# A change to a kernel

A Trainium2 kernel in Tile for eight cores. Each change is traced through the code before it is run; then its result is given, and at the end why.

## The inputs

From the reference program:

~~~python
kernel_name = 'mk_decoder_preln_d1_seqx_r4_c11409'
~~~

The reference program's inputs, by name, type and shape, before any split over the cores:

~~~text
x: bfloat16 [8, 256, 256]
ctx_768: bfloat16 [8, 256, 192]
L0_attn_W_qkvb: bfloat16 [256, 3088]
L0_attn_W_o: bfloat16 [1024, 256]
L0_attn_ln_g: bfloat16 [256]
L0_attn_ln_b: bfloat16 [256]
L0_xattn_Wq: bfloat16 [256, 1024]
L0_xattn_Wk: bfloat16 [192, 1024]
L0_xattn_Wv: bfloat16 [192, 1024]
L0_xattn_Wout: bfloat16 [1024, 256]
L0_xattn_bout: bfloat16 [256]
L0_ffn_router_w: bfloat16 [256, 8]
L0_ffn_w1: bfloat16 [8, 256, 1024]
L0_ffn_w2: bfloat16 [8, 1024, 256]
~~~

## The kernel

This version passes the check below.

~~~python
import numpy as np
from concourse import mybir
import concourse.bass as bass
BF = mybir.dt.bfloat16
F32 = mybir.dt.float32
U32 = mybir.dt.uint32
AF = mybir.ActivationFunctionType
OP = mybir.AluOpType
AX = mybir.AxisListType
MESH = ("core_a", "core_b", "hbm")
GROUPS = [list(range(8))]
def input_shard_spec():
    return {
        "L0_xattn_Wq": (None, MESH),
        "L0_xattn_Wk": (None, MESH),
        "L0_xattn_Wv": (None, MESH),
        "L0_ffn_w1": (MESH, None, None),
        "L0_ffn_w2": (MESH, None, None),
    }
def _consts():
    import ml_dtypes
    p = np.arange(128)
    t, b = p // 16, p % 16
    same_b = b[:, None] == b[None, :]
    strict = same_b & (t[:, None] < t[None, :])
    incl = same_b & (t[:, None] <= t[None, :])
    same_t = t[:, None] == t[None, :]
    l1 = same_t & (b[:, None] < b[None, :])
    u = t[:, None] < t[None, :]
    blk = np.zeros((128, 2))
    blk[:64, 0] = 1
    blk[64:, 1] = 1
    iota = np.broadcast_to(np.arange(1, 257), (128, 256))
    cb = np.concatenate([np.eye(128), -1.0 * strict, incl, blk, l1, u, same_t, np.ones((128, 128)), iota], axis=1)
    cf = np.concatenate([
        np.eye(128), np.ones((128, 128)),
        np.broadcast_to(np.arange(8), (128, 8)),
        1 + p[:, None] + 128 * np.arange(16)[None, :],
        np.broadcast_to(256.0 * np.arange(8) + 1, (128, 8)),
    ], axis=1)
    spread = np.zeros((8, 4, 2, 64))
    for h in range(8):
        spread[h, h // 2, h % 2] = 1
    own = np.zeros((8, 128, 256), np.float32)
    for c in range(8):
        m = np.zeros((2, 8, 8))
        m[:, :, c] = 1
        own[c, :, :128] = m.reshape(1, 128)
        m = np.zeros((2, 8, 8))
        m[:, c, :] = 1
        own[c, :, 128:] = m.reshape(1, 128)
    return (cb.astype(ml_dtypes.bfloat16), cf.astype(np.float32), own, spread.reshape(8, 512).astype(ml_dtypes.bfloat16))
def kernel(tc, ins, outs):
    nc = tc.nc
    out = outs[0]
    EPS = 1e-5
    GAP_LN = 9
    LAG = 2
    SM = 1.5 / float(np.sqrt(128.0))
    KN2 = (60.0 / (16.0 * SM)) ** 2
    cb_np, cf_np, own_np, cs_np = _consts()
    cb_d = nc.inline_tensor(cb_np)
    cf_d = nc.inline_tensor(cf_np)
    own_d = nc.inline_tensor(own_np)
    cs_d = nc.inline_tensor(cs_np)
    pid_a = nc.sync.partition_id()
    import contextlib
    import itertools
    with contextlib.ExitStack() as es:
        P = lambda name, bufs=1: es.enter_context(tc.sbuf_pool(name=name, bufs=bufs))
        wp = P("weights")
        st = P("state")
        tmp = P("tmp", 2)
        tmp3 = P("tmp3", 4)
        tmp1 = P("tmp1", 1)
        psS = es.enter_context(tc.psum_pool(name="psS", bufs=3))
        psO = es.enter_context(tc.psum_pool(name="psO", bufs=3))
        psM = es.enter_context(tc.psum_pool(name="psM", bufs=2))
        cur = {"p": "s"}
        def M(name, dt=F32, n=512, tag=None):
            tag = tag or cur["p"]
            pool = {"s": psS, "o": psO, "m": psM}[tag]
            return pool.tile([128, n], dt, name=name, tag=tag)
        zero = wp.tile([128, 512], BF, name="zero")
        nc.vector.memset(zero[:], 0.0)
        ones1 = wp.tile([1, 512], BF, name="ones1")
        nc.vector.memset(ones1[:], 1.0)
        neg1 = wp.tile([128, 1], F32, name="neg1")
        nc.vector.memset(neg1[:], -1.0)
        xt = [st.tile([128, 256], BF, name=f"xt{g}") for g in range(2)]
        def load_x(g):
            src = ins["x"][:, 128 * g:128 * g + 128, :].rearrange("t (b r) d -> t b r d", r=8)
            nc.sync.dma_start(out=xt[g][:], in_=src[:, :, bass.ds(pid_a, 1), :].rearrange("t b o d -> t (b o) d"))
        load_x(0)
        idt = wp.tile([128, 128], BF, name="idt")
        nc.scalar.dma_start(out=idt[:], in_=cb_d[:, 0:128])
        wqkv = [wp.tile([128, 2, 1544], BF, name=f"wqkv{hf}") for hf in range(2)]
        wsrc = ins["L0_attn_W_qkvb"].rearrange("(k p) n -> p k n", p=128)
        cm = wp.tile([128, 258], BF, name="cm")
        ctx = wp.tile([128, 16, 192], BF, name="ctx")
        csrc = ins["ctx_768"].rearrange("b s c -> (b s) c").rearrange("(p j) c -> p j c", j=16)
        for hf in range(2):
            for k in range(2):
                nc.sync.dma_start(out=wqkv[hf][:, k, :], in_=wsrc[:, k, 1544 * hf:1544 * hf + 1544])
            if hf == 0:
                nc.sync.dma_start(out=cm[:], in_=cb_d[:, 128:386])
        nc.sync.dma_start(out=ctx[:], in_=csrc)
        load_x(1)
        cb = wp.tile([128, 768], BF, name="cb")
        nc.sync.dma_start(out=cb[:], in_=cb_d[:, 386:1154])
        cf = wp.tile([128, 288], F32, name="cf")
        nc.sync.dma_start(out=cf[:], in_=cf_d[:, :])
        spread = wp.tile([8, 512], BF, name="spread")
        nc.sync.dma_start(out=spread[:], in_=cs_d[:, :])
        vecs = wp.tile([128, 3, 256], BF, name="vecs")
        for i, nme in enumerate(("L0_attn_ln_g", "L0_attn_ln_b", "L0_xattn_bout")):
            nc.sync.dma_start(out=vecs[:, i], in_=ins[nme].rearrange("(o n) -> o n", o=1).to_broadcast([128, 256]))
        wkv = wp.tile([96, 2, 2, 128], BF, name="wkv")
        for i, nme in enumerate(("L0_xattn_Wk", "L0_xattn_Wv")):
            nc.sync.dma_start(out=wkv[:, :, i], in_=ins[nme].rearrange("(k p) n -> p k n", p=96))
        wo = wp.tile([128, 8, 256], BF, name="wo")
        nc.sync.dma_start(out=wo[:], in_=ins["L0_attn_W_o"].rearrange("(k p) n -> p k n", p=128))
        wq = wp.tile([128, 2, 128], BF, name="wq")
        nc.sync.dma_start(out=wq[:], in_=ins["L0_xattn_Wq"].rearrange("(k p) n -> p k n", p=128))
        wout = wp.tile([128, 8, 256], BF, name="wout")
        nc.sync.dma_start(out=wout[:], in_=ins["L0_xattn_Wout"].rearrange("(k p) n -> p k n", p=128))
        rw = wp.tile([128, 2, 8], BF, name="rw")
        nc.sync.dma_start(out=rw[:], in_=ins["L0_ffn_router_w"].rearrange("(k p) n -> p k n", p=128))
        w1 = wp.tile([128, 2, 1024], BF, name="w1")
        nc.sync.dma_start(out=w1[:], in_=ins["L0_ffn_w1"][0].rearrange("(k p) n -> p k n", p=128))
        w2 = wp.tile([128, 8, 256], BF, name="w2")
        nc.sync.dma_start(out=w2[:], in_=ins["L0_ffn_w2"][0].rearrange("(k p) n -> p k n", p=128))
        own = wp.tile([128, 256], F32, name="own")
        nc.sync.dma_start(out=own[:], in_=own_d[bass.ds(pid_a, 1)].rearrange("o p n -> (o p) n"))
        rwc = wp.tile([128, 2, 8], F32, name="rwc")
        ident = idt[:]
        maskT = cm[:, 0:256]
        blk2 = cm[:, 256:258]
        L1m, Um, STm = cb[:, 0:128], cb[:, 128:256], cb[:, 256:384]
        ones_b = cb[:, 384:512]
        iota = cb[:, 512:768]
        identf = cf[:, 0:128]
        ones_f = cf[:, 128:256]
        iota8 = cf[:, 256:264]
        slotid = cf[:, 264:280]
        mh = wp.tile([128, 1], F32, name="mh")
        nc.gpsimd.memset(mh[:], -0.5)
        mhalf = mh[:]
        def center_router():
            pc = M("prw", tag="o")
            for k in range(2):
                nc.tensor.matmul(pc[:, 0:8], lhsT=ones_b, rhs=rw[:, k, :], start=(k == 0), stop=(k == 1))
            mn = wp.tile([128, 8], F32, name="rwmean")
            nc.vector.tensor_scalar(mn[:], pc[:, 0:8], 1.0 / 256, None, OP.mult)
            nc.vector.tensor_tensor(rwc[:], rw[:], mn[:].unsqueeze(1).to_broadcast([128, 2, 8]), OP.subtract)
        def rstd_of(src, nm):
            s6 = tmp.tile([128, 6], F32, name=f"s6{nm}", tag=f"s6{nm[-1]}")
            nc.vector.bn_stats(s6[:], src)
            mv = tmp.tile([128, 2], F32, name=f"mv{nm}", tag=f"mv{nm[-1]}")
            nc.vector.bn_aggr(mv[:], s6[:])
            ve = tmp.tile([128, 1], F32, name=f"ve{nm}", tag=f"ve{nm[-1]}")
            nc.vector.tensor_scalar(ve[:], mv[:, 1:2], EPS, None, OP.add)
            rs = tmp.tile([128, 1], F32, name=f"rs{nm}", tag=f"rs{nm[-1]}")
            nc.gpsimd.tensor_tensor(rs[:], ve[:], mhalf, OP.pow)
            return mv[:, 0:1], rs[:]
        h32 = [st.tile([128, 256], F32, name=f"h32{g}") for g in range(2)]
        hT = [st.tile([128, 2, 128], BF, name=f"hT{g}") for g in range(2)]
        phi = [[st.tile([128, 8, 128], BF, name=f"phi{g}{hf}") for hf in range(2)] for g in range(2)]
        Y = [[st.tile([128, 512], BF, name=f"Y{g}{hf}") for hf in range(2)] for g in range(2)]
        AT = [st.tile([128, 16, 256], BF, name=f"AT{g}", tag=f"AT{g}") for g in range(2)]
        gam = [[st.tile([128, 8], F32, name=f"gam{g}{hf}") for hf in range(2)] for g in range(2)]
        rmB = [[st.tile([128, 512], BF, name=f"rmB{g}{hf}") for hf in range(2)] for g in range(2)]
        x1 = [st.tile([128, 256], F32, name=f"x1{g}") for g in range(2)]
        x1nT = [st.tile([128, 2, 128], BF, name=f"x1nT{g}") for g in range(2)]
        xall = [st.tile([128, 8, 2, 128], BF, name=f"xall{g}") for g in range(2)]
        w4 = [wqkv[hf][:].rearrange("p k (h c) -> p k h c", c=193) for hf in range(2)]
        wqk = [wp.tile([128, 2, 2, 512], BF, name=f"wqk{hf}") for hf in range(2)]
        def run(gen):
            for _ in gen:
                pass
        def wqk_copy(hf, k, kq, eng):
            off = 64 - 64 * kq
            eng(wqk[hf][:, k, kq, :].rearrange("p (h c) -> p h c", c=64), w4[hf][:, k, :, off:off + 64])
        def transpose_to(dst, src_bf, nm):
            pt = M(f"pt{nm}", BF, 1024)
            for k in range(2):
                nc.tensor.transpose(pt[:, 128 * k:128 * k + 128], src_bf[:, 128 * k:128 * k + 128], ident)
            return nc.vector.tensor_copy(dst[:].rearrange("p k n -> p (k n)"), pt[:, :256])
        def fw_ln(g):
            s6 = tmp.tile([128, 6], F32, name=f"s6a{g}", tag=f"s6{g}")
            nc.vector.bn_stats(s6[:], xt[g][:])
            yield
            mv = tmp.tile([128, 2], F32, name=f"mva{g}", tag=f"mv{g}")
            nc.vector.bn_aggr(mv[:], s6[:])
            yield
            ve = tmp.tile([128, 1], F32, name=f"vea{g}", tag=f"ve{g}")
            nc.vector.tensor_scalar(ve[:], mv[:, 1:2], EPS, None, OP.add)
            rs = tmp.tile([128, 1], F32, name=f"rsa{g}", tag=f"rs{g}")
            nc.gpsimd.tensor_tensor(rs[:], ve[:], mhalf, OP.pow)
            yield
            hb = tmp1.tile([128, 256], BF, name=f"hb{g}", tag=f"hb{g}")
            nc.vector.tensor_scalar(hb[:], xt[g][:], mv[:, 0:1], rs[:], OP.subtract, OP.mult)
            nc.gpsimd.tensor_scalar(h32[g][:], xt[g][:], mv[:, 0:1], rs[:], OP.subtract, OP.mult)
            yield
            transpose_to(hT[g], hb, f"h{g}")
        def fw_front(g, hf, kqs=(0, 1)):
            for kq in kqs:
                pk = M(f"pk{g}{hf}{kq}")
                nc.tensor.matmul(pk[:], lhsT=ones1[:, 0:128], rhs=ones1[:], start=True, stop=True, skip_group_check=True)
                if g == 0:
                    yield
                for jj in range(4):
                    for k in range(2):
                        nc.tensor.matmul(pk[:, 128 * jj:128 * jj + 128], lhsT=wqk[hf][:, k, kq, 128 * jj:128 * jj + 128], rhs=hT[g][:, k, :], start=False, stop=True, skip_group_check=True)
                e1 = tmp.tile([128, 512], F32, name=f"e1{g}{hf}{kq}", tag=f"e1{g}")
                nc.scalar.activation(e1[:], pk[:], AF.Exp, bias=neg1[:])
                nc.vector.scalar_tensor_tensor(phi[g][hf][:, 4 * kq:4 * kq + 4, :].rearrange("p b n -> p (b n)"), e1[:], 1.0, pk[:], OP.min, OP.max)
                yield
        def fw_beta(g, hf):
            sb = M(f"sb{g}{hf}")
            for k in range(2):
                nc.tensor.matmul(sb[:, 0:8], lhsT=hT[g][:, k, :], rhs=w4[hf][:, k, :, 192], start=(k == 0), stop=(k == 1))
            be = tmp.tile([128, 8], F32, name=f"be{g}{hf}", tag=f"be{g}")
            nc.scalar.activation(be[:], sb[:, 0:8], AF.Tanh, scale=0.5)
            yield
            sm = M(f"sm{g}{hf}")
            for j in range(8):
                nc.tensor.matmul(sm[:, 2 * j:2 + 2 * j], lhsT=phi[g][hf][:, j, :], rhs=blk2, start=True, stop=True)
            nk = tmp.tile([128, 16], F32, name=f"nk{g}{hf}", tag=f"nk{g}")
            nc.vector.tensor_copy(nk[:], sm[:, 0:16])
            rr = rrs[g, hf] = tmp.tile([128, 16], F32, name=f"rr{g}{hf}", tag=f"rr{g}")
            nc.vector.reciprocal(rr[:], nk[:])
            nc.vector.scalar_tensor_tensor(be[:], be[:], 1.0, rr[:, 0:8], OP.add, OP.mult)
            nc.vector.scalar_tensor_tensor(gam[g][hf][:], be[:], 0.5, rr[:, 0:8], OP.mult, OP.mult)
            nks[g, hf] = nk
        def fw_v(g, hf):
            pv = M(f"pv{g}{hf}")
            for k in range(2):
                nc.tensor.matmul(pv[:], lhsT=hT[g][:, k, :], rhs=w4[hf][:, k, :, 128:192], start=(k == 0), stop=(k == 1))
            yield
            nc.vector.tensor_tensor(Y[g][hf][:].rearrange("p (h d) -> p h d", d=64), pv[:].rearrange("p (h d) -> p h d", d=64),
                                    nks[g, hf][:, 0:8].unsqueeze(2).to_broadcast([128, 8, 64]), OP.mult)
        nks = {}
        apool = {}
        rrs = {}
        def fw_gram(g, hf):
            for jj in range(2):
                yield
                pg = [M(f"pg{g}{hf}{jj}{r}", tag=("m" if g else None)) for r in range(2)]
                for q in range(2):
                    j = 2 * jj + q
                    for r in range(2):
                        ph = phi[g][hf][64 * r:64 * r + 64]
                        nc.tensor.matmul(pg[r][:, 256 * q:256 * q + 256].rearrange("p (a n) -> p a n", a=2), lhsT=ph[:, j, :],
                                         rhs=ph.rearrange("p (a j) n -> p a j n", a=2)[:, :, j, :], start=True, stop=True)
                for r in range(2):
                    for q in range(2):
                        hh = 2 * (2 * jj + q) + r
                        h = 8 * hf + hh
                        if r == 1 and hf + jj + q < 3:
                            raw = tmp.tile([128, 256], BF, name=f"raw{g}{h}", tag=f"raw{g}")
                            nc.scalar.activation(raw[:], pg[r][:, 256 * q:256 * q + 256], AF.Copy, scale=gam[g][hf][:, hh:hh + 1])
                            apool[g] = (nc.vector if g else nc.gpsimd).tensor_tensor(AT[g][:, h, :], raw[:], maskT, OP.mult)
                        else:
                            nc.vector.scalar_tensor_tensor(AT[g][:, h, :], pg[r][:, 256 * q:256 * q + 256], gam[g][hf][:, hh:hh + 1], maskT, OP.mult, OP.mult)
        def fw_scale(g, hf, rr):
            run(fw_scale2(g, hf, rr))
        def fw_scale2(g, hf, rr):
            pr = M(f"pr{g}{hf}")
            nc.tensor.transpose(pr[:8, 0:128], rr[:, 8:16], identf)
            rT = tmp1.tile([8, 128], BF, name=f"rT{g}{hf}", tag=f"rT{g}")
            nc.vector.tensor_scalar(rT[:], pr[:8, 0:128], 0.125, None, OP.mult)
            yield
            yield
            pb = M(f"pb{g}{hf}")
            for j in range(4):
                nc.tensor.matmul(pb[:, 128 * j:128 * j + 128], lhsT=spread[:, 128 * j:128 * j + 128], rhs=rT[:], start=True, stop=True)
            nc.scalar.copy(rmB[g][hf][:], pb[:])
        def fw_iter(g, f, it, nch):
            w = 1024 // nch
            fn = [tmp.tile([128, w], BF, name=f"f{g}{it}{c}", tag=f"f{g}{c}") for c in range(nch)]
            pfs = []
            for c in range(nch):
                pf = M(f"pf{g}{it}{c}", tag="so"[c % 2])
                pfs.append(pf)
                yv = Y[g][c * w // 512][:, (c * w) % 512:(c * w) % 512 + w]
                onact = c % 2
                if onact:
                    nc.tensor.matmul(pf[:, :w], lhsT=ident, rhs=yv, start=True, stop=True, skip_group_check=True)
                for hh in range(w // 64):
                    h = c * (w // 64) + hh
                    mm = nc.tensor.matmul(pf[:, 64 * hh:64 * hh + 64], lhsT=AT[g][:, h, 0:128], rhs=f[c][:, 64 * hh:64 * hh + 64],
                                     start=not onact, stop=True, skip_group_check=True)
                if onact:
                    nc.scalar.copy(fn[c][:], pf[:, :w])
                else:
                    nc.vector.tensor_tensor(fn[c][:], yv, pf[:, :w], OP.add)
            return fn, mm
        def fw_back(g, f, nch):
            w = 1024 // nch
            oT = tmp1.tile([128, 8, 128], BF, name=f"oT{g}", tag=f"oT{g}")
            for c in range(2):
                yield
                po = M(f"po{g}{c}")
                for jj in range(4):
                    for r in range(2):
                        h = 2 * (4 * c + jj) + r
                        o0 = 64 * h % w
                        nc.tensor.matmul(po[64 * r:64 * r + 64, 128 * jj:128 * jj + 128], lhsT=f[64 * h // w][:, o0:o0 + 64], rhs=AT[g][:, h, 128:256], start=True, stop=True, skip_group_check=True)
                nc.vector.tensor_tensor(oT[:, 4 * c:4 * c + 4].rearrange("p a b -> p (a b)"), po[:], rmB[g][c][:], OP.mult)
            for _ in range(2):
                yield
            pa = M(f"pa{g}")
            for j in range(8):
                nc.tensor.matmul(pa[:, :256], lhsT=oT[:, j, :], rhs=wo[:, j, :], start=(j == 0), stop=(j == 7))
            y = tmp1.tile([128, 256], F32, name=f"y{g}", tag=f"y{g}")
            nc.vector.tensor_tensor(y[:], h32[g][:], pa[:, :256], OP.add)
            mu, rs = rstd_of(y[:], f"b{g}")
            u = tmp1.tile([128, 256], F32, name=f"u{g}", tag=f"u{g}")
            nc.vector.scalar_tensor_tensor(u[:], y[:], mu, vecs[:, 0], OP.subtract, OP.mult)
            xb = tmp1.tile([128, 256], F32, name=f"xb{g}", tag=f"xb{g}")
            with tc.issue_after(apool[0].ins):
                nc.gpsimd.tensor_tensor(xb[:], xt[g][:], vecs[:, 1], OP.add)
            nc.vector.scalar_tensor_tensor(x1[g][:], u[:], rs, xb[:], OP.mult, OP.add)
            mu, rs = rstd_of(x1[g][:], f"c{g}")
            xn = tmp1.tile([128, 256], BF, name=f"xn{g}", tag=f"xn{g}")
            nc.vector.tensor_scalar(xn[:], x1[g][:], mu, rs, OP.subtract, OP.mult)
            for _ in range(GAP_LN):
                yield
            transpose_to(x1nT[g], xn, f"x{g}")
            with tc.collective(replica_groups=GROUPS, shared_outs=[xall[g][:]], sems=1) as cc:
                n = cc.remote_dma_broadcast_einops(xall[g][:], x1nT[g][:], remote_sem=cc.sems[0], repeat="R p k n -> S p R k n")
                cc.wait_inc(cc.sems[0], n, acquire=[xall[g][:]])
        ctxT = [st.tile([128, 2048], BF, name=f"ctxT{k}", tag=f"ctxT{k}") for k in range(2)]
        KT = st.tile([128, 2048], BF, name="KT")
        V = st.tile([128, 16, 129], BF, name="V")
        nc.gpsimd.memset(V[:, :, 128:129], 1.0)
        def ctx_t():
            for jj in range(4):
                for k in range(2):
                    pt = M(f"pc{jj}{k}", BF, 1024, tag="m")
                    for q in range(4):
                        nc.tensor.transpose(pt[:96, 128 * q:128 * q + 128], ctx[:, 4 * jj + q, 96 * k:96 * k + 96], ident)
                    nc.scalar.copy(ctxT[k][:96, 512 * jj:512 * jj + 512], pt[:96, :512])
                    yield
        def kproj():
            for c in range(4):
                pk = M(f"pkk{c}", tag="m")
                for k in range(2):
                    nc.tensor.matmul(pk[:], lhsT=wkv[:, k, 0], rhs=ctxT[k][:96, 512 * c:512 * c + 512], start=(k == 0), stop=(k == 1))
                nc.scalar.copy(KT[:, 512 * c:512 * c + 512], pk[:])
                yield
        def vproj():
            for c in range(4):
                pk = M(f"pvv{c}", tag="o")
                for q in range(4):
                    j = 4 * c + q
                    for k in range(2):
                        nc.tensor.matmul(pk[:, 128 * q:128 * q + 128], lhsT=ctxT[k][:96, 128 * j:128 * j + 128], rhs=wkv[:, k, 1], start=(k == 0), stop=(k == 1))
                nc.scalar.copy(V[:, 4 * c:4 * c + 4, 0:128], pk[:].rearrange("p (a b) -> p a b", a=4))
                yield
        sno = [st.tile([128, 16], BF, name=f"sno{g}") for g in range(2)]
        reo = [st.tile([128, 8, 16], BF, name=f"reo{g}") for g in range(2)]
        for g in range(2):
            nc.gpsimd.memset(sno[g][:], 0.0)
        def guard():
            pm = M("pgm", tag="m")
            for k in range(2):
                nc.tensor.matmul(pm[:, :128], lhsT=wq[:, k, :], rhs=wq[:, k, :], start=(k == 0), stop=(k == 1))
            gm = tmp1.tile([128, 128], BF, name="gm", tag="gm")
            nc.scalar.copy(gm[:], pm[:, :128])
            kks = []
            for c in range(4):
                yield
                pk = M(f"pgk{c}", tag="m")
                nc.tensor.matmul(pk[:], lhsT=gm[:], rhs=KT[:, 512 * c:512 * c + 512], start=True, stop=True)
                kk = tmp1.tile([128, 512], BF, name=f"kk{c}", tag=f"kk{c}")
                nc.vector.tensor_tensor(kk[:], pk[:], KT[:, 512 * c:512 * c + 512], OP.mult)
                kks.append(kk)
            yield
            pn = M("pgn", tag="m")
            for c in range(4):
                for q in range(4):
                    nc.tensor.matmul(pn[:, 4 * c + q:4 * c + q + 1], lhsT=kks[c][:, 128 * q:128 * q + 128], rhs=ones_b[:, 0:1], start=True, stop=True, skip_group_check=True)
            km = tmp1.tile([128, 1], F32, name="km", tag="km")
            nc.vector.reduce_max(km[:], pn[:, 0:16], axis=AX.X)
            fl = tmp1.tile([128, 1], BF, name="fl", tag="fl")
            nc.vector.tensor_scalar(fl[:], km[:], KN2, None, OP.is_ge)
            yield
            pz = M("pgz", tag="m")
            nc.tensor.matmul(pz[:, 0:1], lhsT=ones_b, rhs=fl[:], start=True, stop=True)
            for g in range(2):
                nc.vector.tensor_scalar(sno[g][:, 8:9], pz[:, 0:1], 0.5, None, OP.is_ge)
        aT = [st.tile([128, 8, 128], BF, name=f"aT{g}") for g in range(2)]
        aR = [st.tile([128, 8, 128], BF, name=f"aR{g}") for g in range(2)]
        def qproj(g):
            qT = tmp1.tile([128, 2, 512], BF, name=f"qT{g}", tag=f"qT{g}")
            for c in range(2):
                pq = M(f"pq{g}{c}")
                for k in range(2):
                    nc.tensor.matmul(pq[:].rearrange("p (r n) -> p r n", r=4), lhsT=wq[:, k, :], rhs=xall[g][:, 4 * c:4 * c + 4, k, :], start=(k == 0), stop=(k == 1))
                nc.scalar.copy(qT[:, c], pq[:])
            return qT
        lastpr = [None]
        def attn(g, qT):
            po = [M(f"po{g}{b}", tag="o") for b in range(3)]
            for b in range(3):
                nc.tensor.matmul(po[b][:, 0:387], lhsT=zero[:, 0:128], rhs=zero[:, 0:387], start=True, stop=True, skip_group_check=True)
            prs = {}
            def scores(n):
                j, c = n // 2, n % 2
                pS = M(f"pS{g}{j}{c}", tag="s")
                nc.tensor.matmul(pS[:], lhsT=KT[:, 128 * j:128 * j + 128], rhs=qT[:, c, :], start=True, stop=True)
                prs[n] = lastpr[0] = tmp3.tile([128, 512], BF, name=f"pr{g}{j}{c}", tag="pr")
                nc.scalar.activation(prs[n][:], pS[:], AF.Exp, scale=SM)
            for n in range(LAG):
                scores(n)
            for n in range(32):
                if n + LAG < 32:
                    scores(n + LAG)
                j, c = n // 2, n % 2
                for rr in range(4):
                    r = 4 * c + rr
                    nc.tensor.matmul(po[r // 3][:, 129 * (r % 3):129 * (r % 3) + 129], lhsT=prs[n][:, 128 * rr:128 * rr + 128], rhs=V[:, j, :], start=False, stop=True, skip_group_check=True)
                yield
            rl = tmp.tile([128, 8], F32, name=f"rl{g}", tag=f"rl{g}")
            for b in range(3):
                nr = 3 if b < 2 else 2
                pv = po[b][:, 0:129 * nr].rearrange("p (r n) -> p r n", n=129)
                nc.vector.reciprocal(rl[:, 3 * b:3 * b + nr], pv[:, :, 128])
                if b == 2:
                    for r in range(6, 8):
                        nc.scalar.activation(aT[g][:, r, :], pv[:, r - 6, 0:128], AF.Copy, scale=rl[:, r:r + 1])
                    continue
                nc.vector.tensor_tensor(aT[g][:, 3 * b:3 * b + nr, :], pv[:, :, 0:128], rl[:, 3 * b:3 * b + nr].unsqueeze(2).to_broadcast([128, nr, 128]), OP.mult)
            exchange(g)
        def exchange(g):
            with tc.collective(replica_groups=GROUPS, shared_outs=[aR[g][:]], sems=1) as cc:
                n = cc.remote_dma_broadcast_einops(aR[g][:], aT[g][:], remote_sem=cc.sems[0], rearrange="R p S n -> S p R n")
                cc.wait_inc(cc.sems[0], n, acquire=[aR[g][:]])
        def attn_max(g):
            cur["p"] = "s"
            qT = tmp1.tile([128, 2, 512], BF, name=f"qT{g}", tag=f"qT{g}")
            for c in range(2):
                pq = M(f"fq{g}{c}")
                for k in range(2):
                    nc.tensor.matmul(pq[:].rearrange("p (r n) -> p r n", r=4), lhsT=wq[:, k, :], rhs=xall[g][:, 4 * c:4 * c + 4, k, :], start=(k == 0), stop=(k == 1))
                nc.vector.tensor_copy(qT[:, c], pq[:])
            for r in range(8):
                q = qT[:, r // 4, 128 * (r % 4):128 * (r % 4) + 128]
                m4 = tmp.tile([128, 4], F32, name=f"m4{g}{r}", tag="m4")
                for c in range(4):
                    pS = M(f"fS{g}{r}{c}")
                    nc.tensor.matmul(pS[:], lhsT=q, rhs=KT[:, 512 * c:512 * c + 512], start=True, stop=True)
                    nc.vector.reduce_max(m4[:, c:c + 1], pS[:], axis=AX.X)
                nb = tmp.tile([128, 1], F32, name=f"nb{g}{r}", tag="nb")
                nc.vector.reduce_max(nb[:], m4[:], axis=AX.X)
                nc.vector.tensor_scalar(nb[:], nb[:], -SM, None, OP.mult)
                po = M(f"fo{g}{r}", tag="o")
                for c in range(4):
                    pS = M(f"fT{g}{r}{c}")
                    nc.tensor.matmul(pS[:], lhsT=q, rhs=KT[:, 512 * c:512 * c + 512], start=True, stop=True)
                    pr = tmp3.tile([128, 512], BF, name=f"fp{g}{r}{c}", tag="pr")
                    nc.scalar.activation(pr[:], pS[:], AF.Exp, bias=nb[:], scale=SM)
                    pt = M(f"ft{g}{r}{c}", BF, 1024, tag="m")
                    for b in range(4):
                        nc.tensor.transpose(pt[:, 128 * b:128 * b + 128], pr[:, 128 * b:128 * b + 128], ident)
                    pT = tmp3.tile([128, 512], BF, name=f"fU{g}{r}{c}", tag="pr")
                    nc.vector.tensor_copy(pT[:], pt[:, 0:512])
                    for b in range(4):
                        nc.tensor.matmul(po[:, 0:129], lhsT=pT[:, 128 * b:128 * b + 128], rhs=V[:, 4 * c + b, :], start=(c + b == 0), stop=(c + b == 6))
                rl = tmp.tile([128, 1], F32, name=f"fl{g}{r}", tag="frl")
                nc.vector.reciprocal(rl[:], po[:, 128:129])
                nc.vector.tensor_scalar(aT[g][:, r, :], po[:, 0:128], rl[:], None, OP.mult)
            exchange(g)
        x2 = [st.tile([128, 256], F32, name=f"x2{g}") for g in range(2)]
        gate = [st.tile([128, 1], F32, name=f"gate{g}") for g in range(2)]
        snx = [st.tile([128, 256], BF, name=f"snx{g}") for g in range(2)]
        rex = {}
        fi = [st.tile([128, 1], F32, name=f"fi{g}") for g in range(2)]
        def warm(n, rhs, name, tag="m"):
            pw = M(name, tag=tag)
            for _ in range(n):
                nc.tensor.matmul(pw[:], lhsT=zero[:, 0:128], rhs=rhs, start=True, stop=True)
        def post(g):
            rex[g] = st.tile([128, 8, 256], BF, name=f"rex{g}", tag=f"rex{g}")
            xb = tmp1.tile([128, 256], F32, name=f"xc{g}", tag=f"xb{g}")
            nc.gpsimd.tensor_tensor(xb[:], x1[g][:], vecs[:, 2], OP.add)
            aX = tmp1.tile([128, 8, 128], BF, name=f"aX{g}", tag=f"oT{g}")
            for hf in range(2):
                paT = M(f"paT{g}{hf}", BF, 1024)
                for h in range(4):
                    nc.tensor.transpose(paT[:, 128 * h:128 * h + 128], aR[g][:, 4 * hf + h, :], ident)
                (nc.scalar.copy if hf else nc.vector.tensor_copy)(aX[:, 4 * hf:4 * hf + 4].rearrange("p a b -> p (a b)"), paT[:, 0:512])
            yield
            yield
            px = M(f"px{g}")
            for h in range(8):
                nc.tensor.matmul(px[:, :256], lhsT=aX[:, h, :], rhs=wout[:, h, :], start=(h == 0), stop=(h == 7))
            nc.vector.tensor_tensor(x2[g][:], xb[:], px[:, :256], OP.add)
            yield
            yield
            pt = M(f"ptf{g}")
            xT = tmp1.tile([128, 256], F32, name=f"xT{g}", tag=f"xT{g}")
            for k in range(2):
                nc.tensor.transpose(pt[:, 128 * k:128 * k + 128], x2[g][:, 128 * k:128 * k + 128], identf)
            nc.scalar.copy(xT[:], pt[:, :256])
            yield
            pL = M(f"pL{g}")
            for k in range(2):
                nc.tensor.matmul(pL[:, 0:8], lhsT=xT[:, 128 * k:128 * k + 128], rhs=rwc[:, k, :], start=(k == 0), stop=(k == 1))
            mu, rs = rstd_of(x2[g][:], f"d{g}")
            m8 = tmp.tile([128, 8], F32, name=f"m8{g}", tag=f"m8{g}")
            nc.vector.max(m8[:], pL[:, 0:8])
            i8 = tmp.tile([128, 8], U32, name=f"i8{g}", tag=f"i8{g}")
            nc.vector.max_index(i8[:], m8[:], pL[:, 0:8])
            nc.vector.tensor_copy(fi[g][:], i8[:, 0:1])
            nc.vector.tensor_scalar(sno[g][:, 0:8], iota8, fi[g][:], None, OP.is_equal)
            nc.vector.tensor_scalar(snx[g][:], x2[g][:], mu, rs, OP.subtract, OP.mult)
            with tc.collective(replica_groups=GROUPS, shared_outs=[reo[g][:], rex[g][:]], sems=2) as cc:
                n0 = cc.remote_dma_broadcast_einops(reo[g][:], sno[g][:], remote_sem=cc.sems[0], repeat="R p n -> S p R n")
                n1 = cc.remote_dma_broadcast_einops(rex[g][:], snx[g][:], remote_sem=cc.sems[1], repeat="R p n -> S p R n")
                cc.wait_inc(cc.sems[0], n0, acquire=[reo[g][:]])
                cc.wait_inc(cc.sems[1], n1, acquire=[rex[g][:]])
            nm = tmp.tile([128, 1], F32, name=f"nm{g}", tag=f"nm{g}")
            nc.vector.tensor_scalar(nm[:], m8[:, 0:1], -1.0, rs, OP.mult, OP.mult)
            ex = tmp.tile([128, 8], F32, name=f"ex{g}", tag=f"ex{g}")
            se = tmp.tile([128, 1], F32, name=f"se{g}", tag=f"se{g}")
            nc.scalar.activation(ex[:], pL[:, 0:8], AF.Exp, bias=nm[:], scale=rs, accum_out=se[:])
            nc.vector.reciprocal(gate[g][:], se[:])
            if g == 1:
                gd = tmp.tile([128, 8], F32, name="gd", tag=f"gd{g}")
                nc.scalar.activation(gd[:], ex[:], AF.Gelu_apprx_tanh)
        def moe(load_flag):
            OH = [reo[g][:, :, 0:8] for g in range(2)]
            tot = [tmp1.tile([128, 8], BF, name=f"tot{g}", tag=f"tot{g}") for g in range(2)]
            t1 = tmp1.tile([128, 128], F32, name="t1", tag="t1")
            oo = tmp1.tile([128, 128], F32, name="oo", tag="oo")
            pp = M("pp")
            pg = [pp[:, 64 * g:64 * g + 64].rearrange("p (r e) -> p r e", e=8) for g in range(2)]
            pa = pp[:, 0:128].rearrange("p (i e) -> p i e", e=8)
            v3 = lambda tl, g: tl[:, 64 * g:64 * g + 64].rearrange("p (r e) -> p r e", e=8)
            kw = dict(stop=True, skip_group_check=True)
            for g in range(2):
                with nc.allow_low_precision("small integer counts are exact in bf16"):
                    nc.vector.reduce_sum(tot[g][:], OH[g].rearrange("p r e -> p e r"), axis=AX.X)
                if g == 0:
                    nc.tensor.matmul(pa, lhsT=Um, rhs=tot[0][:].unsqueeze(1).to_broadcast([128, 16, 8]), start=True, **kw)
                    nc.tensor.matmul(pg[1], lhsT=STm, rhs=tot[0][:].unsqueeze(1).to_broadcast([128, 8, 8]), start=False, **kw)
                if g == 1 and load_flag:
                    warm(9, zero[:], "warm3")
                for r in range(7):
                    nc.tensor.matmul(pg[g][:, r + 1:, :], lhsT=ident, rhs=OH[g][:, r:r + 1, :].to_broadcast([128, 7 - r, 8]), start=False, **kw)
                nc.tensor.matmul(pg[g], lhsT=L1m, rhs=tot[g][:].unsqueeze(1).to_broadcast([128, 8, 8]), start=False, **kw)
                if g == 1:
                    nc.tensor.matmul(pa, lhsT=Um, rhs=tot[1][:].unsqueeze(1).to_broadcast([128, 16, 8]), start=False, **kw)
                nc.vector.tensor_tensor(v3(t1, g), OH[g], v3(own, g), OP.mult)
                nc.gpsimd.tensor_tensor(v3(oo, g), OH[g], v3(own[:, 128:256], g), OP.mult)
            pos = tmp1.tile([128, 128], F32, name="pos", tag="pos")
            nc.scalar.copy(pos[:], pp[:, 0:128])
            t2 = tmp1.tile([128, 128], F32, name="t2", tag="t2")
            nc.vector.scalar_tensor_tensor(t2[:], pp[:, 0:128], 1.0, t1[:], OP.add, OP.mult)
            pe = tmp1.tile([128, 16], F32, name="pe", tag="pe")
            nc.vector.reduce_sum(pe[:], t2[:].rearrange("p (i e) -> p i e", e=8), axis=AX.X)
            npe = tmp1.tile([128, 16], F32, name="npe", tag="npe")
            nc.gpsimd.tensor_scalar(npe[:], pe[:], -1.0, None, OP.mult)
            sel = st.tile([128, 16, 256], BF, name="sel", tag="AT0")
            onact = (5, 9, 13)
            for i in range(16):
                if i in onact:
                    ab = tmp.tile([128, 256], BF, name=f"ab{i}", tag="ab")
                    nc.scalar.activation(ab[:], iota, AF.Abs, bias=npe[:, i:i + 1])
                    nc.scalar.activation(sel[:, i, :], ab[:], AF.Relu, scale=-1.0, bias=1.0)
                else:
                    lastsel = nc.vector.tensor_scalar(sel[:, i, :], iota, pe[:, i:i + 1], None, OP.is_equal)
            if load_flag:
                warm(5, zero[:], "warm4")
            pX = [M(f"pX{k}", tag="o") for k in range(2)]
            for i in range(16):
                for k in range(2):
                    nc.tensor.matmul(pX[k][:, :256], lhsT=rex[i // 8][:, i % 8, 128 * k:128 * k + 128], rhs=sel[:, i, :], start=(i == 0), stop=(i == 15))
            xin = tmp1.tile([128, 2, 256], BF, name="xin", tag="xin")
            nc.vector.tensor_copy(xin[:, 0], pX[0][:, :256])
            nc.scalar.copy(xin[:, 1], pX[1][:, :256])
            bad = None
            if load_flag:
                fs = tmp1.tile([128, 1], F32, name="fs", tag="fs")
                nc.vector.reduce_sum(fs[:], reo[1][:, :, 8], axis=AX.X)
                fsi = tmp1.tile([128, 1], mybir.dt.int32, name="fsi", tag="fsi")
                nc.vector.tensor_copy(fsi[:], fs[:])
                bad = nc.values_load(fsi[0:1, 0:1], min_val=0, max_val=8)
            nc.gpsimd.tensor_tensor(oo[:], pos[:], oo[:], OP.mult)
            gi = tmp1.tile([128, 2], F32, name="gi", tag="gi")
            with tc.issue_after(lastsel.ins):
                nc.vector.tensor_reduce(gi[:], oo[:].rearrange("p (g j) -> p g j", g=2), axis=AX.X, op=OP.add)
            gb = tmp1.tile([128, 2], F32, name="gb", tag="gb")
            nc.vector.tensor_scalar(gb[:], gi[:], 256.0, 8192.0, OP.is_ge, OP.mult)
            nc.vector.tensor_tensor(gi[:], gi[:], gb[:], OP.add)
            dg = tmp1.tile([128, 2, 128], F32, name="dg", tag="dg")
            for g in range(2):
                nc.vector.tensor_scalar(gb[:, g:g + 1], fi[g][:], 256.0, 1.0, OP.mult, OP.add)
                nc.vector.tensor_tensor(gi[:, g:g + 1], gi[:, g:g + 1], gb[:, g:g + 1], OP.add)
                nc.vector.tensor_scalar(dg[:, g], identf, gi[:, g:g + 1], None, OP.mult)
            pG = M("pG", tag="m")
            nc.tensor.matmul(pG[:, :256], lhsT=ones_f, rhs=dg[:].rearrange("p g n -> p (g n)"), start=True, stop=True)
            gidx = tmp1.tile([128, 256], mybir.dt.float16, name="gidx", tag="gidx")
            nc.vector.tensor_copy(gidx[:], pG[:, :256])
            selT = st.tile([128, 16, 256], BF, name="selT", tag="AT1")
            for i in list(range(0, 16, 2)) + list(range(1, 16, 2)):
                nc.vector.tensor_scalar(selT[:, i, :], gidx[:], slotid[:, i:i + 1], None, OP.is_equal)
            yall = [st.tile([128, 8, 256], BF, name=f"yall{sb}", tag=f"ctxT{sb}") for sb in range(2)]
            hid = [tmp1.tile([128, 8, 128], BF, name=f"hid{sb}", tag=f"hid{sb}") for sb in range(2)]
            ysb = [tmp1.tile([128, 256], BF, name=f"ysb{sb}", tag=f"ysb{sb}") for sb in range(2)]
            for sb in range(2):
                for fb in range(2):
                    pH = M(f"pH{sb}{fb}")
                    for q in range(4):
                        f0 = 128 * (4 * fb + q)
                        for k in range(2):
                            nc.tensor.matmul(pH[:, 128 * q:128 * q + 128], lhsT=w1[:, k, f0:f0 + 128], rhs=xin[:, k, 128 * sb:128 * sb + 128], start=(k == 0), stop=(k == 1))
                    nc.scalar.activation(hid[sb][:, 4 * fb:4 * fb + 4, :].rearrange("p a b -> p (a b)"), pH[:], AF.Gelu_apprx_tanh)
            for sb in range(2):
                pY = M(f"pY{sb}", tag="m")
                for f in range(8):
                    nc.tensor.matmul(pY[:, :256], lhsT=hid[sb][:, f, :], rhs=w2[:, f, :], start=(f == 0), stop=(f == 7))
                nc.scalar.copy(ysb[sb][:], pY[:, :256])
            with tc.collective(replica_groups=GROUPS, shared_outs=[yall[0][:], yall[1][:]], sems=2) as cc:
                ns = [cc.remote_dma_broadcast_einops(yall[sb][:], ysb[sb][:], remote_sem=cc.sems[sb], repeat="R p n -> S p R n") for sb in range(2)]
                for sb in range(2):
                    cc.wait_inc(cc.sems[sb], ns[sb], acquire=[yall[sb][:]])
            fin = [tmp1.tile([128, 256], BF, name=f"fin{g}", tag=f"fin{g}") for g in range(2)]
            fall = [st.tile([128, 8, 256], BF, name=f"fall{g}", tag=f"rex{g}") for g in range(2)]
            if load_flag:
                warm(6, zero[:], "warm5")
            pF = [M(f"pF{g}") for g in range(2)]
            for sb in range(2):
                for g in range(2):
                    for i in range(8):
                        nc.tensor.matmul(pF[g][:, :256], lhsT=selT[:, 2 * i + sb, 128 * g:128 * g + 128], rhs=yall[sb][:, i, :], start=(sb == 0 and i == 0), stop=(sb == 1 and i == 7))
                    if sb:
                        nc.vector.scalar_tensor_tensor(fin[g][:], pF[g][:, :256], gate[g][:], x2[g][:], OP.mult, OP.add)
            with tc.collective(replica_groups=GROUPS, shared_outs=[fall[0][:], fall[1][:]], sems=2) as cc:
                ns = [cc.remote_dma_broadcast_einops(fall[g][:], fin[g][:], remote_sem=cc.sems[g], repeat="R p n -> S p R n") for g in range(2)]
                for g in range(2):
                    cc.wait_inc(cc.sems[g], ns[g], acquire=[fall[g][:]])
            for g in range(2):
                dst = out[:, 128 * g:128 * g + 128, :].rearrange("t (b r) d -> t b (r d)", r=8)
                (nc.sync if g else nc.scalar).dma_start(out=dst, in_=fall[g][:].rearrange("p r d -> p (r d)"))
            return bad
        def zip_run(a, b, ta, tb, start=0):
            for n, _ in enumerate(a):
                if n >= start:
                    cur["p"] = tb
                    next(b, None)
                cur["p"] = ta
            cur["p"] = tb
            run(b)
            cur["p"] = ta
        sc1 = []
        def pause(n):
            for _ in range(n):
                yield
        def h1_rest():
            f = Y[1]
            ch = [chain(c) for c in range(2)]
            next(gr[1][0], None)
            yield
            next(gr[1][1])
            yield
            next(gr[1][1])
            yield
            next(ch[0])
            yield
            next(gr[1][1], None)
            yield
            next(ch[0])
            yield
            n = 0
            for k in range(8):
                for _ in range(1 + k % 2):
                    next(ch[1 - n % 2], None)
                    n += 1
                if k in (4, 6):
                    run(sc1[k // 2 - 2])
                yield
            for x in ch:
                run(x)
            run(sc1[0])
            run(sc1[1])
            f = fin_f
            for _ in fw_back(1, f, 2):
                yield
        fin_f = [None, None]
        def chain(c):
            f = Y[1][c]
            for it in range(7):
                t = tmp.tile([128, 512], BF, name=f"f1{it}{c}", tag=f"f1{c}")
                pf = M(f"pf1{it}{c}")
                for hh in range(8):
                    nc.tensor.matmul(pf[:, 64 * hh:64 * hh + 64], lhsT=AT[1][:, 8 * c + hh, 0:128], rhs=f[:, 64 * hh:64 * hh + 64], start=True, stop=True, skip_group_check=True)
                nc.vector.tensor_tensor(t[:], Y[1][c][:], pf[:], OP.add)
                f = fin_f[c] = t
                yield
        def use(tag, gen, n=1):
            old, cur["p"] = cur["p"], tag
            for _ in range(n):
                next(gen, None)
            cur["p"] = old
        fr = [[[fw_front(0, hf, (kq,)) for kq in range(2)] for hf in range(2)], [fw_front(1, hf) for hf in range(2)]]
        fb = [[fw_beta(g, hf) for hf in range(2)] for g in range(2)]
        fv = [[fw_v(g, hf) for hf in range(2)] for g in range(2)]
        ln = [fw_ln(g) for g in range(2)]
        ct, kp, vp, gd = ctx_t(), kproj(), vproj(), guard()
        gr = [[fw_gram(g, hf) for hf in range(2)] for g in range(2)]
        VC, SC = nc.vector.tensor_copy, nc.scalar.copy
        E = mybir.EngineType
        with tc.manual_schedule(engines={E.PE, E.Activation, E.DVE, E.Pool}):
            use("s", fr[0][0][0])
            use("s", fr[0][0][1])
            warm(10, zero[:], "warm0")
            use("s", ln[0], 5)
            for k in range(2):
                wqk_copy(0, k, 0, VC)
                wqk_copy(0, k, 1, SC)
            wqk_copy(1, 0, 0, VC)
            use("s", fr[0][0][0])
            use("s", fr[0][0][1])
            use("o", fb[0][0])
            use("o", fv[0][0])
            use("m", fr[0][1][0])
            use("m", fr[0][1][1])
            warm(3, zero[:], "warm6", "s")
            wqk_copy(1, 1, 0, SC)
            wqk_copy(1, 1, 1, VC)
            wqk_copy(1, 0, 1, VC)
            use("o", fb[0][0])
            use("m", fr[0][1][0])
            use("o", fv[0][0])
            use("s", gr[0][0], 2)
            use("m", fr[0][1][1])
            use("o", fb[0][1])
            use("s", gr[0][0])
            use("o", fv[0][1])
            use("o", fb[0][1])
            use("s", gr[0][1], 2)
            use("o", fv[0][1])
            use("m", ct, 2)
            use("s", gr[0][1])
            use("m", ct, 1)
            cur["p"] = "s"
            f = [Y[0][c // 2][:, 256 * (c % 2):256 * (c % 2) + 256] for c in range(4)]
            sc = [fw_scale2(0, hf, rrs[0, hf]) for hf in range(2)]
            for it in range(7):
                f, mm = fw_iter(0, f, it, 4)
                if it <= 5:
                    use("m", ct)
                if it >= 1:
                    use("m", sc[(it - 1) // 3])
                use("m", ln[1], 1)
        with tc.manual_schedule(engines={E.PE}):
            bk = fw_back(0, f, 4)
            use("s", bk, 3)
            use("m", kp, 2)
            use("s", bk, 2)
            use("m", kp, 2)
            center_router()
            use("m", fr[1][0], 2)
            use("o", fb[1][0])
            use("o", vp, 2)
            next(gd)
            use("s", fr[1][1], 2)
            run(bk)
            use("o", fb[1][1])
            use("o", vp, 3)
            use("o", fv[1][0])
            use("o", fb[1][0])
            use("o", fv[1][0])
            use("o", fv[1][1])
            use("o", fb[1][1])
            use("o", fv[1][1])
            sc1 += [fw_scale2(1, hf, rrs[1, hf]) for hf in range(2)]
            use("m", gr[1][0], 2)
            use("s", sc1[0])
            use("s", sc1[1])
            cur["p"] = "s"
            q0 = qproj(0)
            zip_run(attn(0, q0), h1_rest(), "s", "m")
            use("m", gd, 2)
            q1 = qproj(1)
            zip_run(attn(1, q1), itertools.chain(gd, pause(2), post(0)), "s", "m", 1)
            cur["p"] = "s"
            warm(9, lastpr[0][:], "warm1")
            for n, _ in enumerate(post(1)):
                if n in (1, 3, 4):
                    warm(2 if n == 1 else 1, zero[:], f"warm2{n}")
            bad = moe(True)
        with tc.If(bad > 0):
            for g in range(2):
                attn_max(g)
            for g in range(2):
                run(post(g))
            moe(False)
~~~

## The check

Each version is built for the chip and then run in the instruction-level simulator with its race detector on. The run must end, and the outputs must be finite and agree with the reference within bounds. A version can fail by a data race, a semaphore race, a deadlock, NaN or inf, wrong values, a read of memory that it has not written, or a refusal by the build. The simulator fills memory that was never written with NaN and refuses most reads of bytes that still belong to an earlier tile. Tile gives a tile its slot at its first write; tiles of one tag take their slots in the order in which the code first writes them, while other ready work may be reordered; a deadlock over slots is found when the kernel is built. The race detector takes semaphore waits and drains, with what follows from them, as order. Queue order serves between TensorE's matmuls and transposes, except in the row-tile case below; on another engine it does not order a compute instruction's write after an earlier compute instruction's read, whatever the distance. It also counts as data races, when nothing orders them, two engines on one PSUM bank and 32-partition quadrant, reads included; two matmuls from different row tiles of one tiling mode into one bank and quadrant; and two Pool instructions in which different Q7 cores both read or both write the same 16 partitions, the cores being counted from each operand's start partition. A wait on an engine's compute instruction covers its earlier compute instructions. Most reads of SBUF or PSUM bytes last written under another tensor's name are refused, padding included.

## Change 1, to the kernel above

~~~diff
--- before.py
+++ after.py
@@ -214,7 +214,10 @@
                         nc.tensor.matmul(pk[:, 128 * jj:128 * jj + 128], lhsT=wqk[hf][:, k, kq, 128 * jj:128 * jj + 128], rhs=hT[g][:, k, :], start=False, stop=True, skip_group_check=True)
                 e1 = tmp.tile([128, 512], F32, name=f"e1{g}{hf}{kq}", tag=f"e1{g}")
                 nc.scalar.activation(e1[:], pk[:], AF.Exp, bias=neg1[:])
-                nc.vector.scalar_tensor_tensor(phi[g][hf][:, 4 * kq:4 * kq + 4, :].rearrange("p b n -> p (b n)"), e1[:], 1.0, pk[:], OP.min, OP.max)
+                if g == 0:
+                    yield
+                with after_xn(g):
+                    nc.vector.scalar_tensor_tensor(phi[g][hf][:, 4 * kq:4 * kq + 4, :].rearrange("p b n -> p (b n)"), e1[:], 1.0, pk[:], OP.min, OP.max)
                 yield
         def fw_beta(g, hf):
             sb = M(f"sb{g}{hf}")
@@ -230,6 +233,8 @@
             nc.vector.tensor_copy(nk[:], sm[:, 0:16])
             rr = rrs[g, hf] = tmp.tile([128, 16], F32, name=f"rr{g}{hf}", tag=f"rr{g}")
             nc.vector.reciprocal(rr[:], nk[:])
+            if g == 0 and hf == 1:
+                yield
             nc.vector.scalar_tensor_tensor(be[:], be[:], 1.0, rr[:, 0:8], OP.add, OP.mult)
             nc.vector.scalar_tensor_tensor(gam[g][hf][:], be[:], 0.5, rr[:, 0:8], OP.mult, OP.mult)
             nks[g, hf] = nk
@@ -243,6 +248,9 @@
         nks = {}
         apool = {}
         rrs = {}
+        xn_i = []
+        def after_xn(g):
+            return tc.issue_after(xn_i[0].ins) if g else contextlib.nullcontext()
         def fw_gram(g, hf):
             for jj in range(2):
                 yield
@@ -324,7 +332,7 @@
             nc.vector.scalar_tensor_tensor(x1[g][:], u[:], rs, xb[:], OP.mult, OP.add)
             mu, rs = rstd_of(x1[g][:], f"c{g}")
             xn = tmp1.tile([128, 256], BF, name=f"xn{g}", tag=f"xn{g}")
-            nc.vector.tensor_scalar(xn[:], x1[g][:], mu, rs, OP.subtract, OP.mult)
+            xn_i.append(nc.vector.tensor_scalar(xn[:], x1[g][:], mu, rs, OP.subtract, OP.mult))
             for _ in range(GAP_LN):
                 yield
             transpose_to(x1nT[g], xn, f"x{g}")
@@ -338,7 +346,7 @@
         def ctx_t():
             for jj in range(4):
                 for k in range(2):
-                    pt = M(f"pc{jj}{k}", BF, 1024, tag="m")
+                    pt = M(f"pc{jj}{k}", BF, 1024)
                     for q in range(4):
                         nc.tensor.transpose(pt[:96, 128 * q:128 * q + 128], ctx[:, 4 * jj + q, 96 * k:96 * k + 96], ident)
                     nc.scalar.copy(ctxT[k][:96, 512 * jj:512 * jj + 512], pt[:96, :512])
@@ -663,8 +671,10 @@
         def h1_rest():
             f = Y[1]
             ch = [chain(c) for c in range(2)]
+            next(sc1[0])
             next(gr[1][0], None)
             yield
+            next(sc1[1])
             next(gr[1][1])
             yield
             next(gr[1][1])
@@ -717,12 +727,14 @@
         with tc.manual_schedule(engines={E.PE, E.Activation, E.DVE, E.Pool}):
             use("s", fr[0][0][0])
             use("s", fr[0][0][1])
-            warm(10, zero[:], "warm0")
+            warm(8, zero[:], "warm0")
             use("s", ln[0], 5)
             for k in range(2):
                 wqk_copy(0, k, 0, VC)
                 wqk_copy(0, k, 1, SC)
             wqk_copy(1, 0, 0, VC)
+            use("s", fr[0][0][0])
+            use("s", fr[0][0][1])
             use("s", fr[0][0][0])
             use("s", fr[0][0][1])
             use("o", fb[0][0])
@@ -735,25 +747,29 @@
             wqk_copy(1, 0, 1, VC)
             use("o", fb[0][0])
             use("m", fr[0][1][0])
+            use("m", fr[0][1][1])
+            use("m", fr[0][1][0])
+            use("m", fr[0][1][1])
+            use("s", gr[0][0], 2)
+            use("o", fb[0][1])
+            warm(3, zero[:], "warm8", "o")
+            use("o", fb[0][1])
             use("o", fv[0][0])
-            use("s", gr[0][0], 2)
-            use("m", fr[0][1][1])
+            use("s", gr[0][0])
             use("o", fb[0][1])
-            use("s", gr[0][0])
             use("o", fv[0][1])
-            use("o", fb[0][1])
+            use("o", fv[0][1])
             use("s", gr[0][1], 2)
-            use("o", fv[0][1])
-            use("m", ct, 2)
-            use("s", gr[0][1])
-            use("m", ct, 1)
+            warm(2, zero[:], "warm9", "o")
+            use("m", gr[0][1])
+            use("o", ct, 1)
+            warm(3, zero[:], "warm10", "o")
             cur["p"] = "s"
             f = [Y[0][c // 2][:, 256 * (c % 2):256 * (c % 2) + 256] for c in range(4)]
             sc = [fw_scale2(0, hf, rrs[0, hf]) for hf in range(2)]
             for it in range(7):
                 f, mm = fw_iter(0, f, it, 4)
-                if it <= 5:
-                    use("m", ct)
+                use("m", ct)
                 if it >= 1:
                     use("m", sc[(it - 1) // 3])
                 use("m", ln[1], 1)
@@ -763,15 +779,16 @@
             use("m", kp, 2)
             use("s", bk, 2)
             use("m", kp, 2)
-            center_router()
             use("m", fr[1][0], 2)
             use("o", fb[1][0])
             use("o", vp, 2)
-            next(gd)
+            run(bk)
+            use("o", vp)
             use("s", fr[1][1], 2)
-            run(bk)
             use("o", fb[1][1])
             use("o", vp, 3)
+            use("m", gd)
+            center_router()
             use("o", fv[1][0])
             use("o", fb[1][0])
             use("o", fv[1][0])
@@ -780,8 +797,6 @@
             use("o", fv[1][1])
             sc1 += [fw_scale2(1, hf, rrs[1, hf]) for hf in range(2)]
             use("m", gr[1][0], 2)
-            use("s", sc1[0])
-            use("s", sc1[1])
             cur["p"] = "s"
             q0 = qproj(0)
             zip_run(attn(0, q0), h1_rest(), "s", "m")
~~~

### Trace

1. The hunks in order.
- `fw_front`: a yield after the exp for g=0; the phi write sits under `after_xn(g)`. Tiles pk and e1.
- `fw_beta`: a yield for (0,1) before `gam` and `nks` are set.
- `xn_i` and `after_xn` are new; `fw_back` appends its xn instruction.
- `ctx_t`: the tile takes the current tag instead of "m".
- `h1_rest`: `next(sc1[0])` and `next(sc1[1])` are added, tiles pr and rT.
- First schedule: 8 warm matmuls, new order, warm8 to warm10 on "o", last half of `gr[0][1]` on "m", `ct` counts changed.
- Second schedule: `center_router`, `gd`, `run(bk)` and a third `vp` move; the two `use("s", sc1[..])` lines go.

2. Are the yields of `fw_front(0, ...)` matched by calls? Each generator now has ones matmul, then matmuls and exp, then the phi write. `fr[0][0][*]` get one call before warm0 and two after the copies; `fr[0][1][*]` get one, then two. e10 has two slots, and the phi writes of pk000 and pk001 precede e1 of pk010. All of `phi[0][1]` is written before sm01 in the code, so the sequence is complete.

3. `fw_beta(0,1)` needs three calls: sb01, then sm01/nk/rr, then gam and `nks`. Three `use("o", fb[0][1])` are there. `gr[0][1]` and the second call of `fv[0][1]` both follow the third, so gam01 and `nks[0, 1]` exist when read.

4. PSUM in the first block, where PE, Activation, DVE and Pool keep code order. On "o" (3 slots), pv00 stays held from `fv[0][0]`'s first call until its second, which comes after warm8 and sm01. Does that starve the tag? sm00 is read by `nc.vector.tensor_copy(nk[:], sm[:, 0:16])` and sb01 by the Tanh, both earlier in code, so two slots remain for warm8 and sm01. On "s", pk000 and pk001 are held while pth0 takes the third. On "m", pk010 and pk011 fill both slots and no other "m" tile comes before their phi writes. The pair of `gr[0][1]` on "m" then finds both free. No stall.

5. `ct` is called once on "o" and seven times in the loop: eight calls for 4×2 bodies, so every column of ctxT is written. `sc[0]` has its three calls at it=1..3 and `sc[1]` at it=4..6. `ln[1]` needs five of its seven.

6. Is `xn_i[0]` present when `fr[1][0]` asks for it? `fw_back` yields once before each of two po bodies, then twice, then runs pa through xn. Five calls (3+2) reach the append; `use("m", fr[1][0], 2)` follows. xn depends on pa, h32, vecs and Pool work, none of it on later PE instructions. Holding the phi writes behind xn closes no cycle.

7. The moved `run(bk)` transposes xn into an "s" tile and starts the collective; `vp` gets 2+1+3 calls for four bodies. `gd` still has one call here, and `center_router` writes rwc before `post` reads it. These moves keep every write ahead of its reader.

8. `h1_rest` and the scale generators. The relevant lines are `pr = M(f"pr{g}{hf}")` and `rT = tmp1.tile([8, 128], BF, name=f"rT{g}{hf}", tag=f"rT{g}")`. rT10 and rT11 share tag rT1, and `tmp1 = P("tmp1", 1)` gives it one slot. rT10's last reader is the pb10 matmul, reached only by `run(sc1[k // 2 - 2])` at k=4. So the DVE write of rT11, the only reader of pr11, cannot start until pb10 has run on PE.

9. Earlier, `use("s", sc1[1])` put pr11 on "s", which has three slots. Holding one until k=4 left two for the scores, whose tiles are single and freed by their exp. Now the call is inside `zip_run(attn(0, q0), h1_rest(), "s", "m")`, with `cur["p"] = tb`, so pr11 goes on "m": `psM` with `bufs=2`.

10. Running `h1_rest` by hand on "m".
- Call 1: pr10 is transposed, rT10 written, pr10 freed. Then `next(gr[1][0], None)` does jj=1 with two "m" tiles; their DVE/ACT readers free both.
- Call 2: `next(sc1[1])` writes pr11 into one "m" slot. Its reader waits for slot rT1. `next(gr[1][1])` only reaches the yield at the top of jj=0.
- Call 3: `next(gr[1][1])` enters jj=0. `pg = [M(..., tag=("m" if g else None)) for r in range(2)]` asks for two "m" tiles. The q=0, r=0 matmul writes pg[0] into the other slot. The q=0, r=1 matmul must write pg[1], and no slot is free.

11. Can pg[0] be released to let pg[1] in? No: its q=1 matmul is after the blocked one on PE, and both tiles live through the read loop. Can PE skip ahead to pb10? The block is `tc.manual_schedule(engines={E.PE})`, so PE follows the written order, and pb10 is several calls later, at k=4. Can pr11 be freed another way? Its single reader is `nc.vector.tensor_scalar(rT[:], pr[:8, 0:128], ...)`, which needs the slot rT10 holds. DVE being free to reorder does not help.

12. The cycle is: pg[1] of `gr[1][1]` waits on pr11's bank; pr11 waits on the rT11 write; that waits on rT10's release; that waits on pb10; pb10 is behind pg[1] on PE. It does not depend on timing or on which slot is picked. The rest of `h1_rest` adds `chain` tiles, one "m" slot each, never reached.

13. Weighing: the first block, the xn edges and the moved calls close. The slot cycle on "m" and rT1 is certain in every schedule that keeps PE order, and would be found when the kernel is built, before any value is computed. The forecast is a deadlock.

Verdict before the run: it deadlocks (chance of passing: 4 in 100).

### Result

The version deadlocked.

~~~text
concourse.bass_interp.DeadlockException: Deadlock detected!
Tile rT11_1032 (needed by I-1033, InstTensorScalarPtr from kernel.py::280) is waiting for a slot of tag 'rT1' of pool 'tmp1' (bufs=1); all of that tag's slots are held by rT10_1006.
Tile pg1101_1043 (needed by I-1045, InstMatmult from kernel.py::262) is waiting for a slot of tag 'm' of pool 'psM' (bufs=2); all of that tag's slots are held by pg1100_1042, pr11_1030.
If the tiles on a line above must be live at the same time, raise bufs= for their tag or give some of them another tag.
Core 0, ins I-1046, InstMatmult from kernel.py::262 deadlocked waiting for instruction I-1045, InstMatmult from kernel.py::262 to start in instruction I-1046
Core 0, ins I-1047, InstMatmult from kernel.py::262 deadlocked waiting for instruction I-1046, InstMatmult from kernel.py::262 to start in instruction I-1047
Core 0, ins I-1048, InstTensorScalarPtr from kernel.py::273 deadlocked waiting for instruction I-1046, InstMatmult from kernel.py::262 to complete in instruction I-1048
Core 0, ins I-1049, InstTensorScalarPtr from kernel.py::273 deadlocked waiting for instruction I-1046, InstMatmult from kernel.py::262 to complete in instruction I-1049
Core 0, ins I-1049, InstTensorScalarPtr from kernel.py::273 deadlocked waiting for instruction I-1048, InstTensorScalarPtr from kernel.py::273 to start in instruction I-1049
Core 0, ins I-1051, InstActivation from kernel.py::270 deadlocked waiting for instruction I-1045, InstMatmult from kernel.py::262 to complete in instruction I-1051
Core 0, ins I-1051, InstActivation from kernel.py::270 deadlocked waiting for instruction I-1047, InstMatmult from kernel.py::262 to complete in instruction I-1051
Core 0, ins I-1052, InstTensorTensor from kernel.py::271 deadlocked waiting for instruction I-1051, InstActivation from kernel.py::270 to complete in instruction I-1052
Core 0, ins I-1054, InstActivation from kernel.py::270 deadlocked w
~~~

## Trying a fix

Step 12 found this cycle. In the message, rT11_1032 waits for the slot of 'rT1' that rT10_1006 holds; pg1101_1043 waits for 'm', held by pg1100_1042 and pr11_1030. Giving rT11 its own slot frees pr11 while keeping the early scale transposes on "m".

~~~diff
--- before.py
+++ after.py
@@ -277,5 +277,5 @@
             pr = M(f"pr{g}{hf}")
             nc.tensor.transpose(pr[:8, 0:128], rr[:, 8:16], identf)
-            rT = tmp1.tile([8, 128], BF, name=f"rT{g}{hf}", tag=f"rT{g}")
+            rT = tmp1.tile([8, 128], BF, name=f"rT{g}{hf}", tag=f"rT{g}{g * hf}")
             nc.vector.tensor_scalar(rT[:], pr[:8, 0:128], 0.125, None, OP.mult)
             yield
~~~

With rT10 and rT11 in separate slots, DVE can read pr11 without waiting for pb10, so both "m" banks come free for the gram pair. The patch costs 256 bytes per partition, small beside the roughly 198 KB counted for all pools. For g=0 the shared slot stays, its uses being in sequence. The later chain and pb tiles take one "m" bank each. A second hidden fault is possible, but the first block and the xn edges were recounted without one. Chance of passing: 88 in 100.

The patched version passed the check.

The pass confirms that a separate slot for rT11 is enough for the build, and that the moved calls and xn edges pass with it; no run tested those hunks alone. The patch cures the fault and adds no order. It gives up 256 bytes per partition and no part of the change. rT00 and rT01 still share a slot safely, as `sc[0]` ends before `sc[1]` starts. The patched version was not run on a chip.

## Why change 1 failed

The deciding rule is that the tiles of one tag share its slots, and a tile that finds none free waits for an earlier one to be released. It comes from the check's account of slots and from the code.

The passing kernel had the same shared rT tag. There `use("s", sc1[1])` put pr11 in the three-slot "s" tag, which left two for the scores and both "m" slots for the gram pair.

On a chip. The build stops while the instructions are being ordered, so no program exists and nothing reaches a chip.

The trace in hindsight. Steps 8 to 12 decided it, and they hold. Step 1 lists a third `vp` call among the moves, where the diff adds it; step 7 counts it rightly as 2+1+3.

The closings in steps 2 to 7 on the reordered first block, the xn edges and the moved calls lie outside the reported cycle, but the patched version, which differs from the failing one only in the rT tag, passed with them.

To carry over. When a generator's first step moves to a place with a different current PSUM tag, check which slots its tiles then hold and until which later instruction. If the reader that would free them writes a tile whose own tag may have no slot free, trace the release of that tag's slots through the in-order PE stream.
